# A change to a kernel

A Trainium2 kernel in raw Bass. Each change is traced through the code before it is run; then its result is given, and at the end why.

## The inputs

The reference program's inputs, by name, type and shape:

~~~text
x: float32 [32, 128, 128]
ctx_768: float32 [32, 128, 96]
mask_BxS2_bk0: bool [32, 128]
L0_attn_Wq: float32 [128, 128]
L0_attn_bq: float32 [128]
L0_attn_Wk: float32 [128, 128]
L0_attn_bk: float32 [128]
L0_attn_Wv: float32 [128, 128]
L0_attn_bv: float32 [128]
L0_attn_Wo: float32 [128, 128]
L0_attn_bo: float32 [128]
L0_xattn_Wq: float32 [128, 128]
L0_xattn_bq: float32 [128]
L0_xattn_Wk: float32 [96, 128]
L0_xattn_bk: float32 [128]
L0_xattn_Wv: float32 [96, 128]
L0_xattn_bv: float32 [128]
L0_xattn_Wo: float32 [128, 128]
L0_xattn_bo: float32 [128]
L0_ffn_router_w: float32 [128, 8]
L0_ffn_router_b: float32 [8]
L0_ffn_routed_w1: float32 [8, 128, 64]
L0_ffn_routed_w3: float32 [8, 128, 64]
L0_ffn_routed_w2: float32 [8, 64, 128]
L0_ffn_shared_w1: float32 [2, 128, 64]
L0_ffn_shared_w3: float32 [2, 128, 64]
L0_ffn_shared_w2: float32 [2, 64, 128]
L1_attn_W_attn: float32 [128, 384]
L1_attn_b_attn: float32 [384]
L1_attn_W_proj: float32 [128, 128]
L1_attn_b_proj: float32 [128]
L1_xattn_ln_x_g: float32 [96]
L1_xattn_ln_x_b: float32 [96]
L1_xattn_ln_l_g: float32 [128]
L1_xattn_ln_l_b: float32 [128]
L1_xattn_qn_g: float32 [64]
L1_xattn_kn_g: float32 [64]
L1_xattn_Wq: float32 [128, 128]
L1_xattn_Wkv: float32 [256, 96]
L1_xattn_Wlkv: float32 [256, 128]
L1_xattn_Wo: float32 [128, 128]
L1_xattn_bo: float32 [128]
L1_ffn_router_w: float32 [128, 8]
L1_ffn_router_b: float32 [8]
L1_ffn_w1: float32 [8, 128, 512]
L1_ffn_b1: float32 [8, 512]
L1_ffn_w2: float32 [8, 512, 128]
L1_ffn_b2: float32 [8, 128]
~~~

## The kernel

This version passes the check below. Parts that the changes do not touch are left out, as marked.

~~~python
from contextlib import ExitStack
import math
import numpy as np
import concourse.bass as bass
from concourse import mybir
F32, F32R, U8, I32 = mybir.dt.float32, mybir.dt.float32r, mybir.dt.uint8, mybir.dt.int32
BF16 = mybir.dt.bfloat16
ACT, ALU, AX = mybir.ActivationFunctionType, mybir.AluOpType, mybir.AxisListType
P = 128
B, D, DC = 32, 128, 96
H, DH = 16, 8
GB = 4
NG = B // GB
GT = GB * P
E0 = 8
W_FFN0 = 3 * (E0 // 2 + 1) * P + E0
U = 4
LN_EPS = 1e-5
RMS_EPS = 1e-8
CLAMP = 1e4
MASKED = -1e30
HIDDEN = -2.0 ** 99
E1, F1 = 8, 512
C1 = F1 // P
W_LATENT = 6 * P
TB = 2
TT = TB * P
MOST = B * P // TT
N_TILES = 2 * B * P // TT + E1 - 1
ROW = P + 2
EARLY_UNITS, EARLY_GROUPS = 3, 6
N_EARLY = (2 * EARLY_GROUPS * GB * P - E1 * (TT - 1)) // TT
BLANKS = 4
N_ROUTED = -(-((E1 - 1) * B * P + N_TILES * TT) // (P * BLANKS)) * P * BLANKS
NOWHERE = 1 << 20
AW = ["q", "q2", "k", "k2", "v", "o"]
ATT = {"self": 0, "cross": 1, "causal": 2}
N_WEIGHTS = 3 * len(AW) * P
COL_LATENT = 3 * 4
COL_V0 = COL_LATENT + 6
COL_RELU = COL_V0 + 1
COL_ROUTER1 = COL_RELU + E1 * (C1 + 1)
N_COLS = COL_ROUTER1 + E1
N_ROWS_R = 4 * P
R_LATENT = 3 * P
R_VALUES = N_ROWS_R
R_ROUTER0 = R_VALUES + 3 * P
# ... lines 48 to 54 stand in the diff
C_DIAG = N_CONST_R
C_SLOT = C_DIAG + 4
C_ROPE = C_SLOT + 4
C_TURN = C_ROPE + 2 * P
C_TURN_COL = C_TURN + 2 * P
C_EARLIER = C_TURN_COL + 2
C_HEAD = C_EARLIER + E0 * E0
C_DESCEND = C_HEAD + 2
C_FILL = C_DESCEND + E1
C_REGION = C_FILL + MOST
C_TILE = C_REGION + E1
C_TILE_ROW = C_TILE + N_TILES
C_HOME = C_TILE_ROW + N_TILES
N_CONST = C_HOME + 2 * B
PHASE_SEMS = 70
def phase_semaphores(nc, ctx, phase, kind):
    numbers = sorted(nc.free_semaphores)[-2 * PHASE_SEMS:]
    own, other = (numbers[i * PHASE_SEMS:(i + 1) * PHASE_SEMS] for i in (phase % 2, 1 - phase % 2))
    def maker(kind, free):
        def sem(name):
            return ctx.enter_context(nc.semaphore(f"{kind}_{name}", num=next(free)))
        return sem
    return maker(kind, iter(own)), range(other[0], other[-1] + 1), maker("next_" + kind, iter(other))
def batch_columns(tile, it, n):
    return tile[:, bass.ds(it * (8 * P) + n * P, P)]
def load_setup(nc, x, weights, cols, rows, consts, later, sb, sem, ready, routed):
    with ExitStack() as ctx:
        staged = ctx.enter_context(nc.sbuf_tensor("staged_consts", [P, N_CONST_R], F32))
        staged_w = ctx.enter_context(nc.sbuf_tensor("staged_weights", [P, N_WEIGHTS], F32))
        block = ctx.enter_context(nc.Block())
        consts_in, weights_in, rows_in, x_in = sem("consts_in"), sem("weights_in"), sem("rows_in"), sem("x_in")
        split, ones_zero, blank_made = sem("weights_hi_done"), sem("ones_zero"), sem("blank_made")
        turned, values_zero = sem("weights_turned"), sem("values_zero")
        @block.sync
        def _(sp):
# ... lines 90 to 92 left out
            sp.dma_start(staged[:, :], consts[:, 0:N_CONST_R]).then_inc(consts_in, 16)
# ... lines 94 to 97 left out
                load_group(sp, G, ready["x"])
            for name, tile, src in later:
                sp.dma_start(sb[tile][:, :], src).then_inc(ready[name], 16)
            sp.wait_ge(blank_made, 2)
            sp.dma_start(routed.rearrange("(p n r) c -> p n (r c)", p=P, r=BLANKS),
                         sb["blank"][:, :, :].rearrange("p r c -> p (r c)").unsqueeze(1)
                         .broadcast_to([P, N_ROUTED // (P * BLANKS), BLANKS * ROW])).then_inc(ready["blank"], 16)
            sp.wait_ge(x_in, 32)
        @block.gpsimd
        def _(pool):
            pool.memset(sb["head_ones"][:, :, :], 0.0).then_inc(ones_zero, 1)
            pool.memset(sb["blank"][:, :, :], 0.0).then_inc(blank_made, 1)
            pool.wait_ge(blank_made, 1)
            pool.memset(sb["blank"][:, :, P].bitcast(I32), NOWHERE).then_inc(blank_made, 1)
            for m in sb["maxes"]:
                pool.memset(m[:, :], 0.0)
            for v in sb["v"]:
                pool.memset(v[:, :, :, :], 0.0)
            for v in sb["v_sums"]:
                pool.memset(v[:, :, :, :], 0.0).then_inc(values_zero, 1)
            pool.wait_ge(ones_zero, 1)
            for j in range(U):
                pool.memset(sb["head_ones"][:, j, DH * j:DH * (j + 1)], 1.0)
            pool.wait_ge(values_zero, 2)
            for v in sb["v_sums"]:
                for j in range(U):
                    pool.memset(v[:, :, j:H:U, HALF * (j % 2) + DH], 1.0)
        @block.scalar
        def _(act):
            act.dma_start(sb["const"][:, :], consts[:, N_CONST_R:N_CONST]).then_inc(rows_in, 16)
            act.dma_start(sb["cols"][:, :], cols).then_inc(rows_in, 16)
            act.dma_start(sb["rows"][:, :], rows).then_inc(rows_in, 16)
            w_out = weights.rearrange("p (a n c) -> p a n c", n=len(AW), c=P)[:, :, AW.index("o"), :]
            act.dma_start(sb["w_out"][:, :].rearrange("p (a c) -> p a c", c=P), w_out).then_inc(rows_in, 16)
            act.wait_ge(consts_in, 16)
# ... lines 133 to 139 stand in the diff
            dve.wait_ge(rows_in, 64)
            table = lambda c, n: sb["const"][:, c - N_CONST_R:c - N_CONST_R + n]
            made = 0
            for name in "qk":
                c = (ATT["causal"] * len(AW) + AW.index(name)) * P
                w, partner = staged_w[:, c:c + P], staged_w[:, c + P:c + 2 * P]
                c = ATT["causal"] * 4 + AW.index(name)
                bias, partner_bias = sb["cols"][:, c:c + 1], sb["cols"][:, c + 1:c + 2]
                dve.tensor_tensor(w, w, table(C_TURN, P), ALU.mult).then_inc(turned, 1)
                dve.tensor_tensor(partner, partner, table(C_TURN + P, P), ALU.mult).then_inc(turned, 1)
                dve.tensor_tensor(bias, bias, table(C_TURN_COL, 1), ALU.mult).then_inc(turned, 1)
                dve.tensor_tensor(partner_bias, partner_bias, table(C_TURN_COL + 1, 1), ALU.mult).then_inc(turned, 1)
                made += 4
                dve.wait_ge(turned, made)
                dve.tensor_tensor(w, w, partner, ALU.add).then_inc(turned, 1)
                dve.tensor_tensor(bias, bias, partner_bias, ALU.add).then_inc(turned, 1)
                made += 2
            dve.wait_ge(turned, made)
            dve.tensor_copy(sb["w_hi"][:, :], staged_w[:, :]).then_inc(split, 1)
            dve.tensor_copy(sb["rows_hi"][:, :], sb["rows"][:, 0:N_ROWS_R]).then_inc(split, 1)
            dve.wait_ge(split, 2)
            dve.tensor_tensor(sb["w_lo"][:, :], staged_w[:, :], sb["w_hi"][:, :].bitcast(F32), ALU.subtract)
            dve.tensor_tensor(sb["rows_lo"][:, :], sb["rows"][:, 0:N_ROWS_R], sb["rows_hi"][:, :].bitcast(F32), ALU.subtract)
HALF = 16
ONE_PASS = ("self", "causal")
ORDERS = {
    "self": {
        "PE": "T s0 f0 m y f1 q^5 s1 k^6 x^7 w k2^6 q2^5 v^4",
        "ACT": "ln^7 m e0 qh^3 xh^7 kh^5 e1",
        "DVE": "m0 a q^5 mo^10 k^6 m1 xl^7 n v^4 k2^6 q2^5",
        "POOL": "qt^3 bo^6 rs^8 kl^2 km2 kt^4 q1 ql^2 q0",
    },
    "cross": {
        "PE": "T s0 k^3 m y x^4 f0 w q^3 f1 s1 c^4 v^3",
# ... lines 174 to 177 left out
    "causal": {
        "PE": "s0 k^5 T m y f0 s1 x^6 f1 w q^5 v^4",
# ... lines 180 to 183 left out
    "latent": {
        "PE": "T+0 m+0 K+2 w-1 y-2 f+0 L^-9 Z^-11 R^-10 P+5 C^10 o-1 s+2 X^9",
# ... lines 186 to 190 left out
def attention(nc, phase, kinds, sb, bank, context=None, x_ready=None):
# ... lines 192 to 204 left out
    def rows(G, at):
        c = at + ATT[of_group(G)] * P
        return sb["rows"][:, c:c + P]
    cr, hidden = sb["const_r"], sb["hidden"]
    c_rope = C_ROPE - N_CONST_R
    cos, sin = sb["const"][:, c_rope:c_rope + P], sb["const"][:, c_rope + P:c_rope + 2 * P]
    slots = sb["const"][:, U:2 * U]
# ... lines 212 to 218 left out
    S, T = bank[:, 0:2 * GT], bank[:, 2 * GT:6 * GT]
    OM, PB = bank[:, 6 * GT:7 * GT], bank[:, 7 * GT:8 * GT]
    HEADS = OM[:, 0:2 * P]
    def s_bank(u):
        return S[:, (u % 2) * GT:(u % 2 + 1) * GT].rearrange("p (j k) -> p j k", j=U)
    def t_bank(u):
        return T[:, u * GT:(u + 1) * GT]
    AHEAD = {"T": 0, "f0": 0, "f1": 0, "y": -2, "s0": 2, "s1": 2, "m": 1, "w": -1, "e0": 0, "e1": 0, "x0": 0, "x1": 0,
             "m0": 2, "m1": 2, "n": -1, "a": -2, "mc": 1, "q0": 1, "q1": 1, "km2": 2, "km": 3}
    def steps(engine):
        for n in range(-10, NBT + 2):
            found = []
            for number, k in enumerate(kinds):
                order = ORDERS[k][engine].split()
                for place, step in enumerate(order):
# ... lines 234 to 249 left out
    turns, sums = count("POOL", ("kt", "qt")), count("DVE", ("ks", "qs"))
    with ExitStack() as ctx:
        def buf(name, shape, dt=F32):
            return ctx.enter_context(nc.sbuf_tensor(f"{kinds[0]}_{name}", shape, dt))
# ... lines 254 to 268 left out
        q_hi_m = [buf(f"q_hi_m{j}", [P, U, P], F32R) for j in range(2)]
        q_lo_m = [buf(f"q_lo_m{j}", [P, U, P], F32R) for j in range(2)]
        k_hi_m = [buf(f"k_hi_m{j}", [P, U, P], F32R) for j in range(2)]
        neg_max = [buf(f"neg_max{j}", [P, GT], F32R) for j in range(2)]
        probs = [buf(f"probs{j}", [P, U, U, P]) for j in range(2)]
        recip = [buf(f"recip{j}", [P, P]) for j in range(2)]
        o_t = [buf(f"o_t{j}", [P, P]) for j in range(2)]
        by_query, shares = buf("by_query", [P, H, HALF]), buf("shares", [P, H, DH])
        per_query = buf("per_query", [P, H])
        x_transposed, c_transposed, projected = sem("x_transposed"), sem("c_transposed"), sem("projected")
        scored, keyed, shifted = sem("scored"), sem("keyed"), sem("shifted")
        max_transposed, weighted, out_projected = sem("max_transposed"), sem("weighted"), sem("out_projected")
        x_hi_done, c_hi_done, xn_done = sem("x_hi_done"), sem("c_hi_done"), sem("xn_done")
        hi_done, exp_done, neg_max_done = sem("hi_done"), sem("exp_done"), sem("neg_max_done")
        stats_done, mean_done, passed = sem("stats_done"), sem("mean_done"), sem("passed")
        pb_read = sem("pb_read")
        max_done, clipped = sem("max_done"), sem("clipped")
        recip_done, heads_done, x_kept = sem("recip_done"), sem("heads_done"), sem("x_kept")
        heads_read, shares_done = sem("heads_read"), sem("shares_done")
        power_done, var_done, rstd_made, rstd_done = (sem("power_done"), sem("var_done"), sem("rstd_made"),
                                                      sem("rstd_done"))
        full_done, lo_done, k_masked, q_masked = sem("full_done"), sem("lo_done"), sem("k_masked"), sem("q_masked")
        max_clipped, biased, lo_summed = sem("max_clipped"), sem("biased"), sem("lo_summed")
        ctx_loaded, keys_summed, keys_rounded = sem("ctx_loaded"), sem("keys_summed"), sem("keys_rounded")
        block = ctx.enter_context(nc.Block())
        B0 = kinds.index("cross") * B if "cross" in kinds else NBT
        G0 = B0 // GB
        def rows_of(u):
            return slice(32 * u, 32 * u + 32)
        def batch_cols(n):
            return slice((n % GB) * P, (n % GB + 1) * P)
        def parts_of(G):
            return max(rounded["kh", G], rounded["qh", G]), max(remainders["kl", G], remainders["ql", G])
        @block.tensor
        def _(pe):
            def split_matmul(out, l, r):
                pe.matmul(out, l[0], r[0], start=True, stop=False)
                pe.matmul(out, l[0], r[1], start=False, stop=False)
                return pe.matmul(out, l[1], r[0], start=False, stop=True)
# ... lines 308 to 323 stand in the diff
                    pe.wait_ge(k_masked, n + 1)
                if 2 * n + pair > 0:
# ... lines 326 to 332 stand in the diff
                mm.then_inc(scored, 1)
            def key_scores(n):
                causal, clip = kind(n) == "causal", kind(n) == "cross"
                pe.wait_ge(q_masked, 2 * n + 2)
                if n > 0:
                    pe.wait_ge(exp_done, 2 * n)
# ... lines 339 to 345 stand in the diff
                              start=not causal, stop=False)
                for u in range(U):
                    pe.matmul(out[u], k_hi[rows_of(u), batch_cols(n)], q_lo[rows_of(u), :, :], start=False, stop=False)
                for u in range(U):
                    mm = pe.matmul(out[u], k_lo[rows_of(u), batch_cols(n)], q_hi[rows_of(u), :, :],
                                   start=False, stop=clip)
                    if clip and u % 2 == 1:
                        mm.then_inc(keyed, 1)
            def shift(n, pair):
                clip = kind(n) == "cross"
                if pair == 0:
                    pe.wait_ge(neg_max_done, n + 1)
                if clip:
                    pe.wait_ge(clipped, 2 * (n - B0) + pair + 1)
                for u in (2 * pair, 2 * pair + 1):
                    mm = pe.matmul(t_bank(u), cr[rows_of(u), C_ONES + u * P:C_ONES + (u + 1) * P],
                                   neg_max[n % 2][rows_of(u), :], start=False, stop=True, skip_group_check=clip)
                mm.then_inc(shifted, 1)
            def transpose_max(n):
                if kind(n) == "cross":
                    pe.wait_ge(max_clipped, n - B0 + 1)
                else:
                    pe.wait_ge(max_done, 2 * n + 2)
                if n > 0:
                    pe.wait_ge(neg_max_done, n)
                heads_free(n - 2)
                for j in range(U):
                    mm = pe.transpose(OM[:, j * P:(j + 1) * P], maxes[n % 2][:, j * P:(j + 1) * P], sb["ident"][:, :])
                mm.then_inc(max_transposed, 1)
            def weigh(n):
                pe.wait_ge(exp_done, 2 * n + 2)
                heads_free(n)
                pe.wait_ge(neg_max_done, min(n + 3, NBT))
                pe.wait_ge(pb_read, pb_uses["v", n // GB])
                if one_pass(n):
                    out = HEADS.rearrange("p (t a c) -> p t a c", a=2, c=32)
                    for j in range(U):
                        for u in range(U):
                            mm = pe.matmul(out[rows_of(u), :, j // 2, :], V_SUMS[(n // GB) % 2][:, n % GB, U * u + j, :],
# ... lines 385 to 388 left out
                for of, c in ((lambda u, j: V[(n // GB) % 2][:, n % GB, U * u + j, :], 0),
                              (lambda u, j: head_ones[:, j, :], P)):
                    for j in range(U):
                        for u in range(U):
                            mm = pe.matmul(OM[rows_of(u), c:c + P], of(u, j), probs[n % 2][:, u, j, :],
                                           start=j == 0, stop=j == U - 1)
# ... lines 395 to 416 left out
            def project(name, G):
# ... lines 418 to 421 left out
                if name == "v":
                    for b in range(GB):
                        cols = slice(b * P, (b + 1) * P)
# ... lines 425 to 428 left out
            for step, i in steps("PE"):
                if step == "T":
# ... lines 431 to 448 left out
        def _(act):
            def exps(n, pair):
# ... lines 451 to 453 left out
                act.activation(probs[n % 2][:, 2 * pair:2 * pair + 2, :, :].rearrange("p u j q -> p (u j q)"),
                               T[:, 2 * pair * GT:(2 * pair + 2) * GT], ACT.Exp, scale=scale).then_inc(exp_done, 1)
            def copy_neg_max(n):
# ... lines 457 to 459 left out
                act.activation(neg_max[n % 2][:, :], OM, ACT.Copy).then_inc(neg_max_done, 1)
# ... lines 461 to 469 left out
            def hi_of(G, i):
# ... lines 471 to 476 left out
                act.activation(kq_hi[i][G % 2][:, :], full[i][:, :], ACT.Copy).then_inc(hi_done, 1)
# ... lines 478 to 485 left out
            def round_inputs(G):
                act.wait_ge(x_transposed, G + 1)
                act.activation(x_hi[:, :], PB, ACT.Copy).then_inc(x_hi_done, 1)
            def round_context(G):
                act.wait_ge(c_transposed, G - G0 + 1)
                act.activation(c_hi[:, :], PB[0:DC, :], ACT.Copy).then_inc(c_hi_done, 1)
# ... lines 492 to 506 left out
            if "cross" in kinds:
                act.wait_ge(keys_summed, NG)
                act.activation(sb["key_hi"][:, :], sb["key_sums"][:, :], ACT.Copy).then_inc(keys_rounded, 1)
        @block.vector
        def _(dve):
            def head_max(n, pair):
# ... lines 513 to 516 left out
                dve.tensor_reduce(out.rearrange("p j u -> p u j"), S.rearrange("p (u j k) -> p u j k", u=2, j=U),
                                  AX.X, ALU.max, negate=True).then_inc(max_done, 1)
            def clip_scores(n, pair):
                dve.wait_ge(keyed, 2 * (n - B0) + pair + 1)
                t = T[:, 2 * pair * GT:(2 * pair + 2) * GT]
                dve.tensor_scalar(t, t, CLAMP / scale, -CLAMP / scale, ALU.min, ALU.max).then_inc(clipped, 1)
            def normalise(n):
                dve.wait_ge(weighted, n + 1)
                if one_pass(n):
# ... lines 526 to 533 left out
                    dve.tensor_tensor(shares[:, :, :], by_query[:, :, 0:DH],
                                      per_query[:, :].unsqueeze(2).broadcast_to([P, H, DH]), ALU.mult).then_inc(shares_done, 1)
# ... lines 536 to 545 left out
            def rotate(name, G):
# ... lines 547 to 551 left out
                dve.scalar_tensor_tensor(dst[:, :, :], PB.rearrange("p (b t) -> p b t", t=P), bias(G, name),
                                         (sin if second else cos).unsqueeze(1).broadcast_to([P, GB, P]),
                                         ALU.add, ALU.mult).then_inc(pb_read, 1)
            def values(G):
# ... lines 556 to 558 left out
                for j in range(U):
                    at = lambda x: x.rearrange("p (u j d) -> p u j d", u=U, j=U)[:, :, j, :]
                    tile, c = (V_SUMS, HALF * (j % 2)) if of_group(G) in ONE_PASS else (V, DH * j)
                    op = dve.tensor_tensor(tile[G % 2][:, :, j:H:U, c:c + DH],
                                           PB.rearrange("p (b u j d) -> p b u j d", b=GB, u=U, j=U)[:, :, :, j, :],
                                           at(rows(G, R_VALUES)).unsqueeze(1).broadcast_to([P, GB, U, DH]), ALU.add)
# ... lines 565 to 623 left out
        def _(pool):
# ... lines 625 to 637 left out
            def add_bias(G):
                pool.wait_ge(xn_done, G + 1)
                x = x_group(G)
                pool.tensor_tensor(x, x, rows(G, 0).unsqueeze(1).broadcast_to([P, GB, P]), ALU.add).then_inc(biased, 1)
# ... lines 642 to 657 left out
            def mask(n, out, src, done):
                pool.tensor_tensor(out[n % 2][:, :, :],
                                   src[(n // GB) % 2][:, batch_cols(n)].bitcast(F32).unsqueeze(1).broadcast_to([P, U, P]),
                                   slots.unsqueeze(2).broadcast_to([P, U, P]), ALU.mult).then_inc(done, 1)
            def mask_keys(n):
# ... lines 663 to 665 left out
                mask(n, k_hi_m, kq_hi[KEY], k_masked)
            def mask_queries(n, part):
# ... lines 668 to 670 left out
                if part == 0:
                    mask(n, q_hi_m, kq_hi[QUERY], q_masked)
                else:
                    mask(n, q_lo_m, kq_lo[QUERY], q_masked)
# ... lines 675 to 718 left out
def gated_experts(nc, phase, sb, ps, ready):
# ... lines 720 to 723 left out
    table = lambda c, n: sb["const"][:, c - N_CONST_R:c - N_CONST_R + n]
    first_wins = table(C_DESCEND, E0).unsqueeze(1).broadcast_to([P, GB, E0])
# ... lines 726 to 730 left out
    NH = 3
    with ExitStack() as ctx:
        def buf(name, shape, dt=F32):
            return ctx.enter_context(nc.sbuf_tensor(f"ffn0_{name}", shape, dt))
# ... lines 735 to 747 left out
        total, two = buf("total", [P, GB]), buf("two", [P, 2, GB])
# ... lines 749 to 754 left out
        hidden = [buf(f"hidden{i}", [P, GT]) for i in range(NH)]
# ... lines 756 to 779 left out
        def columns(it, G, b=0, width=GT):
            return X[:, bass.ds(it * (2 * GT) + G * GT + b * P, width)]
        def hidden_of(n, k):
            return hidden[k % 2] if k < NB - 1 else hidden[2]
        @block.tensor
        def _(pe):
# ... lines 786 to 791 left out
            def xs(n, cols=slice(0, GT)):
# ... lines 793 to 805 left out
            def spread_gate(it, n, k):
# ... lines 807 to 812 left out
                sel = cr[0:2 * E0, C_PAIR + k * P:C_PAIR + (k + 1) * P]
# ... lines 814 to 838 left out
            def spread_mean(G):
# ... lines 840 to 846 left out
                for b in range(GB):
                    n = GB * G + b
                    mm = pe.matmul(out[:, b * P:(b + 1) * P], v_mean[:, n:n + 1].broadcast_to([P, P]), w_out,
                                   start=True, stop=True)
                mm.then_inc(y_spread, 1)
            def make_logits(it, n):
# ... lines 853 to 857 left out
                for b in range(GB):
                    mm = split_matmul(LG[:, b * E0:(b + 1) * E0], xs(n, slice(b * P, (b + 1) * P)), weight(WU, E0))
# ... lines 860 to 903 left out
        def _(act):
            def copy(out, src, done):
                act.activation(out, src, ACT.Copy).then_inc(done, 1)
# ... lines 907 to 976 left out
        def _(dve):
# ... lines 978 to 991 left out
            def by_expert(x):
                return x.unsqueeze(2).broadcast_to([P, GB, E0])
            def route(it, n, steps):
                base = RS * n
                for s in steps:
# ... lines 997 to 1006 left out
                    if s == 0:
                        op = dve.tensor_tensor(of, LG[:, 0:GB * E0].rearrange("p (b e) -> p b e", e=E0),
                                               router_b.unsqueeze(1).broadcast_to([P, GB, E0]), ALU.add)
# ... lines 1010 to 1030 left out
                    elif s == 16:
                        op = dve.tensor_tensor(shares[:, :, :, :], one_hot[:, :, :, :],
                                               two[:, :, :].unsqueeze(3).broadcast_to([P, 2, GB, E0]), ALU.mult)
# ... lines 1034 to 1041 left out
            def choose(G):
                columns_of = slice(G * GT, (G + 1) * GT)
# ... lines 1044 to 1050 left out
                dve.copy_predicated(X[:, columns_of], flag[:, :].broadcast_to([P, GT]), before).then_inc(chosen, 1)
# ... lines 1052 to 1168 left out
def relu_experts(nc, ctx, sem, sb, ps, w, b2, routed, returned, out, listed_early, listed, spare):
# ... lines 1170 to 1173 left out
    def buf(name, shape, dt=F32):
        return ctx.enter_context(nc.sbuf_tensor(f"relu_{name}", shape, dt))
# ... lines 1176 to 1180 left out
    s_hi, s_lo = ([buf(f"s_{part}{i}", [P, TT], F32R) for i in range(2)] for part in ("hi", "lo"))
    w_hi, w_lo = ([buf(f"w_{part}{i}", [P, F1], F32R) for i in range(2)] for part in ("hi", "lo"))
    hidden = [buf(f"hidden{i}", [P, TT]) for i in range(C1)]
# ... lines 1184 to 1195 left out
    def load_back(queue, k):
        rows = returned[k * B * P:(k + 1) * B * P, :].rearrange("(p b) d -> p (b d)", p=P)
        for H in range(NG // 2):
            part = slice(2 * H * GT, 2 * (H + 1) * GT)
            queue.dma_start(back[k][:, part], rows[:, part]).then_inc(back_in[H], 16)
# ... lines 1201 to 1204 left out
    def tensor(pe):
# ... lines 1206 to 1212 left out
        def up(t, c):
# ... lines 1214 to 1219 left out
            of, out = slice(c * P, (c + 1) * P), HT[i % 2][:, 0:TT]
# ... lines 1221 to 1223 left out
        def down(t, c):
# ... lines 1225 to 1228 left out
            for b in range(TB):
                mm = pe.matmul(YT[t % 2][b][:, 0:P], hidden[i % C1][:, b * P:(b + 1) * P],
# ... lines 1231 to 1244 left out
    def scalar(act):
        def rectify(t, c, r):
# ... lines 1247 to 1250 left out
            act.activation(hidden[i % C1][:, :], HT[i % 2][:, 0:TT], ACT.Relu,
                           bias=sb["cols"][:, bass.ds(r + (COL_RELU + c), 1)]).then_inc(hidden_done, 1)
        def round_slots(t):
# ... lines 1254 to 1256 left out
            act.activation(s_hi[t % 2][:, :], TI[:, 0:TT], ACT.Copy).then_inc(s_hi_done, 1)
# ... lines 1258 to 1272 left out
    def vector(dve):
# ... lines 1274 to 1287 left out
        def weigh(t):
# ... lines 1289 to 1299 left out
            dve.tensor_tensor(y[t % NY][:, :, :], whole[t % 2],
                              slots[t % NX][:, :, P + 1].unsqueeze(2).broadcast_to([P, TB, P]), ALU.mult)\
# ... lines 1302 to 1330 left out
    def sync(sp, early_rows_written, rows_written):
        def load_weights(t):
            at = sp.value_load(tile_w[0:1, t:t + 1], min_val=0, max_val=(E1 - 1) * P)
            if t >= NW:
                sp.wait_ge(y_summed, C1 * (t - NW + 1))
            sp.dma_start(w_tile[t % NW][:, :], w[bass.ds(at, P), :]).then_inc(w_in[t % NW], 16)
# ... lines 1337 to 1362 left out
def latent_attention(nc, phase, sb, ps, t, ready, routed, returned, out):
    kc, HL, DL = DC, 2, D // 2
    X = sb["x"]
    TR, PL, PC, KT, S, T, O, M = ps
# ... lines 1367 to 1375 left out
    table = lambda c, n: sb["const"][:, c - N_CONST_R:c - N_CONST_R + n]
    earlier = table(C_EARLIER, E1 * E1).rearrange("p (a b) -> p a b", b=E1)
    fills = table(C_FILL, MOST).unsqueeze(1).broadcast_to([P, E1, MOST])
    tile_no, tile_row = table(C_TILE, N_TILES), table(C_TILE_ROW, N_TILES)
    region = table(C_REGION, E1)
    home = table(C_HOME, 2 * B).rearrange("p (k b) -> p k b", k=2)
    router = sb["cols"][:, COL_ROUTER1:COL_ROUTER1 + E1]
    UNITS = [range(2 * u, 2 * u + 2) for u in range(NG // 2 - 1)] + [range(NG - 2, NG - 1), range(NG - 1, NG)]
    LAST = {GB * groups[-1] + GB - 1: u for u, groups in enumerate(UNITS)}
    ROUTE, PLACE = 17, 6
# ... lines 1386 to 1410 left out
    with ExitStack() as ctx:
        def buf(name, shape, dt=F32):
            return ctx.enter_context(nc.sbuf_tensor(f"latent_{name}", shape, dt))
# ... lines 1414 to 1449 left out
        one_hot, both = buf("one_hot", [P, 2, PB, E1]), buf("both", [P, PB, E1], F32R)
# ... lines 1451 to 1492 left out
        tiles = relu_experts(nc, ctx, tile_sem, sb, ps, t["w_ffn1"], t["b2_ffn1"], routed, returned, out, listed_early, listed,
                             (mask_rows, kq, unit))
        tiles_tensor, tiles_scalar, tiles_vector, tiles_gpsimd, tiles_sync = tiles
        block = ctx.enter_context(nc.Block())
        def split_parts(tiles, n):
            cols = slice((n % GB) * P, (n % GB + 1) * P)
# ... lines 1499 to 1507 left out
        def by_expert(x, u):
            return x.unsqueeze(2).broadcast_to([P, batches(u), E1])
# ... lines 1510 to 1524 left out
        def _(pe):
# ... lines 1526 to 1545 left out
            def make_logits(u):
                pe.wait_ge(x_t_done, UNITS[u][-1] + 1)
                turn(pe, "L", u)
                for i, G in enumerate(UNITS[u]):
# ... lines 1550 to 1553 left out
            def count_earlier(u):
# ... lines 1555 to 1559 left out
                for b, start, end in [(0, 1, n), (0, n, n + 1)] + [(b, b + 1, n + 1) for b in range(1, n)]:
                    mm = pe.matmul(TR[:, start * E1:end * E1].rearrange("p (b e) -> p b e", e=E1),
                                   cr[:, C_FULL:C_FULL + P],
                                   both[:, b, :].unsqueeze(1).broadcast_to([P, end - start, E1]),
# ... lines 1564 to 1581 left out
            def scores(n):
# ... lines 1583 to 1585 left out
                for h in range(HL):
                    pe.matmul(S[:, h * 2 * P:(h + 1) * 2 * P], q_hi[n % 4][:, h * P:(h + 1) * P], k_hi[n % 4][:, :],
                              start=True, stop=False)
                    mm = pe.matmul(S[:, h * 2 * P + P:(h + 1) * 2 * P], ident_r,
                                   mask_rows[:, n * P:(n + 1) * P].bitcast(F32R), start=False, stop=True)
                mm.then_inc(scored, 1)
            def key_scores(n):
# ... lines 1593 to 1597 left out
                for i in range(2):
                    keys = slice(i * P, (i + 1) * P)
                    split_matmul(T[:, i * 2 * P:(i + 1) * 2 * P], (k_hi[n % 4][:, keys], k_lo[n % 4][:, keys]), q,
# ... lines 1601 to 1605 left out
            def shift(n):
                pe.wait_ge(neg_max_done, n + 1)
                for i in range(2):
                    mm = pe.matmul(T[:, i * 2 * P:(i + 1) * 2 * P], cr[:, C_FULL:C_FULL + P],
# ... lines 1610 to 1632 left out
            for step, i in steps("PE"):
                if step in ("X", "C"):
                    transpose_inputs(step, i)
                else:
                    {"P": project, "K": transpose_keys, "s": scores, "T": key_scores, "m": transpose_max, "f": shift,
# ... lines 1638 to 1647 left out
        def _(act):
            def copy_kq(n):
# ... lines 1650 to 1653 left out
                act.activation(kq[n % 2][:, 0:2 * P], PL[:, 0:2 * P], ACT.Copy).then_inc(kq_done, 1)
                act.activation(kq[n % 2][:, 2 * P:3 * P], PC[:, 0:P], ACT.Copy).then_inc(kq_done, 1)
# ... lines 1656 to 1660 left out
            def copy_values(n):
# ... lines 1662 to 1664 left out
                for i, src in ((1, PC[:, P:2 * P]), (0, PL[:, 2 * P:3 * P])):
                    act.activation(v[n % 8][:, i, :, 0:DL], src.rearrange("p (h d) -> p h d", h=HL), ACT.Copy)\
                        .then_inc(v_done, 1)
            def exps(n):
# ... lines 1669 to 1671 left out
                act.activation(probs[n % 2][:, 0, :], T[:, 0:2 * P], ACT.Exp, scale=DL ** -0.5).then_inc(exp_done, 1)
                act.activation(probs[n % 2][:, 1, :], T[:, 2 * P:4 * P], ACT.Exp, scale=DL ** -0.5,
                               bias=mask_cols[:, n:n + 1]).then_inc(exp_done, 1)
            def key_hi(n):
# ... lines 1676 to 1678 left out
                act.activation(k_hi[n % 4][:, :], KT[:, P:3 * P], ACT.Copy).then_inc(k_hi_done, 1)
                act.activation(q_hi[n % 4][:, :], q_heads[:, :, :].rearrange("p h q -> p (h q)"), ACT.Copy)\
# ... lines 1681 to 1692 left out
            def input_hi(name, G):
# ... lines 1694 to 1697 left out
                act.activation(out[G % 2][:, :], src[:, :], ACT.Copy).then_inc(hi_done, 1)
# ... lines 1699 to 1721 left out
            def repeat_rows(G):
                act.wait_ge(rows_made, G + 1)
                act.activation(rows[G % 4][:, 1, :, 0:P], rows[G % 4][:, 0, :, 0:P], ACT.Copy).then_inc(repeated, 1)
            def keep_rows(G):
# ... lines 1726 to 1728 left out
                act.activation(x_t[G % 2][:, :], TR[:, :], ACT.Copy).then_inc(x_t_done, 1)
# ... lines 1730 to 1735 left out
            def copy_heads(n):
# ... lines 1737 to 1739 left out
                act.activation(o_t[n % 2][:, :], M[:, 0:P], ACT.Copy).then_inc(o_t_done, 1)
# ... lines 1741 to 1755 left out
        def _(dve):
# ... lines 1757 to 1787 left out
            def normalise(n):
# ... lines 1789 to 1792 left out
                dve.tensor_tensor(unit[n % 2][:, :, :].rearrange("p a (h d) -> p (a h) d", d=DL),
                                  kq[n % 2][:, :].rearrange("p (h d) -> p h d", d=DL),
                                  inverse[:, :].unsqueeze(2).broadcast_to([P, 3 * HL, DL]), ALU.mult)\
                    .then_inc(unit_done, 1)
            def split_heads(n):
# ... lines 1798 to 1800 left out
                dve.tensor_tensor(q_heads[:, :, :], KT[:, 0:P].unsqueeze(1).broadcast_to([P, HL, P]),
                                  head_gamma[:, :].unsqueeze(2).broadcast_to([P, HL, P]), ALU.mult)\
                    .then_inc(q_heads_done, 1)
            def largest(n):
# ... lines 1805 to 1807 left out
                dve.tensor_reduce(maxes[:, 0:HL], S[:, :].rearrange("p (h k) -> p h k", h=HL), AX.X, ALU.max,
# ... lines 1809 to 1813 left out
            def spread_max(n):
# ... lines 1815 to 1817 left out
                dve.tensor_tensor(neg_max[:, :, :], M[:, 0:P].unsqueeze(1).broadcast_to([P, HL, P]),
                                  diag.unsqueeze(2).broadcast_to([P, HL, P]), ALU.mult).then_inc(neg_max_done, 1)
            def divide(n):
# ... lines 1821 to 1827 left out
                dve.tensor_tensor(heads[:, :, :], o[:, :, 0:DL], recip[:, :].unsqueeze(2).broadcast_to([P, HL, DL]),
# ... lines 1829 to 1853 left out
            def route(u):
                at, n = ROUTE * u, batches(u)
                first_wins = table(C_DESCEND, E1).unsqueeze(1).broadcast_to([P, n, E1])
                def step(k):
                    if at + k - 1 > 0:
                        dve.wait_ge(routed_step, at + k - 1)
                dve.wait_ge(logits_made, u + 1)
                step(1)
                dve.tensor_tensor(of_unit(logits, u), TR[:, 0:n * E1].rearrange("p (b e) -> p b e", e=E1),
                                  router_b.unsqueeze(1).broadcast_to([P, n, E1]), ALU.add).then_inc(routed_step, 1)
                for k, of in enumerate((logits, rest)):
# ... lines 1865 to 1892 left out
            def set_gates(u):
                at, n = ROUTE * u, batches(u)
                dve.wait_ge(second_done, u + 1)
                dve.wait_ge(routed_step, at + 14)
                dve.tensor_scalar(total[:, 0:n], e_second[:, 0:n], 1.0, None, ALU.add).then_inc(routed_step, 1)
                dve.wait_ge(routed_step, at + 15)
# ... lines 1899 to 1901 left out
                dve.wait_ge(routed_step, at + 16)
                dve.tensor_tensor(gates[:, 1, 0:n], e_second[:, 0:n], gates[:, 0, 0:n], ALU.mult).then_inc(routed_step, 1)
                dve.wait_ge(routed_step, at + 17)
                for i, G in enumerate(UNITS[u]):
                    rows_free(dve, G)
                    mine = slice(i * GB, (i + 1) * GB)
                    dve.tensor_copy(rows[G % 4][:, :, :, P + 1], gates[:, :, mine]).then_inc(labelled, 1)
                    dve.tensor_copy(rows[G % 4][:, :, :, P].bitcast(I32), home[:, :, G * GB:(G + 1) * GB])\
                        .then_inc(labelled, 1)
            def set_places(u):
                at, n = PLACE * u, batches(u)
                dve.wait_ge(counted, u + 1)
                dve.wait_ge(placed, at) if u > 0 else dve.wait_ge(setup_steps, SETUP)
                dve.tensor_tensor(of_unit(ranked, u), TR[:, 0:n * E1].rearrange("p (b e) -> p b e", e=E1),
                                  base[:, :].unsqueeze(1).broadcast_to([P, n, E1]), ALU.add).then_inc(placed, 1)
                dve.wait_ge(placed, at + 1)
# ... lines 1918 to 1920 left out
                dve.wait_ge(placed, at + 3)
                dve.tensor_reduce(place[:, :, 0:n], chosen[:, :, 0:n, :], AX.X, ALU.add).then_inc(placed, 1)
                dve.tensor_tensor(base[:, :], base[:, :], TR[:, n * E1:(n + 1) * E1], ALU.add).then_inc(placed, 1)
                dve.wait_ge(placed, at + 4)
# ... lines 1925 to 1928 left out
                if u == EARLY_UNITS - 1:
                    dve.wait_ge(placed, at + PLACE)
                    dve.tensor_copy(base_early[:, :], base[:, :]).then_inc(early_step, 1)
                    list_early_tiles()
            def list_early_tiles():
                now = slice(0, N_EARLY)
# ... lines 1935 to 1940 left out
                dve.tensor_tensor(fill[:, :, :], n_rows[:, :].unsqueeze(2).broadcast_to([P, E1, MOST]), fills, ALU.is_ge)\
# ... lines 1942 to 1945 left out
                dve.tensor_tensor(tiles_of[:, :, :], earlier, n_full[:, :].unsqueeze(1).broadcast_to([P, E1, E1]), ALU.mult)\
# ... lines 1947 to 1950 left out
                firsts = first_tile[:, :].unsqueeze(1).broadcast_to([P, N_EARLY, E1])
                dve.tensor_tensor(at_or_after[:, now, :], tile_no[:, now].unsqueeze(2).broadcast_to([P, N_EARLY, E1]), firsts,
# ... lines 1953 to 1973 left out
            def list_tiles():
                n = PLACE * len(UNITS)
                left, late = N_TILES - N_EARLY, slice(N_EARLY, N_TILES)
# ... lines 1977 to 1982 left out
                dve.tensor_tensor(fill[:, :, :], n_rows[:, :].unsqueeze(2).broadcast_to([P, E1, MOST]), fills, ALU.is_gt)\
# ... lines 1984 to 1989 left out
                dve.tensor_tensor(tiles_of[:, :, :], earlier, n_left[:, :].unsqueeze(1).broadcast_to([P, E1, E1]),
# ... lines 1991 to 1996 left out
                dve.tensor_tensor(at_or_after[:, late, :], tile_no[:, late].unsqueeze(2).broadcast_to([P, left, E1]),
                                  first_tile[:, :].unsqueeze(1).broadcast_to([P, left, E1]), ALU.is_ge).then_inc(placed, 1)
# ... lines 1999 to 2004 left out
                dve.tensor_tensor(at_or_after[:, late, :], at_or_after[:, late, :],
                                  rise[:, :].unsqueeze(1).broadcast_to([P, left, E1]), ALU.mult).then_inc(placed, 1)
# ... lines 2007 to 2038 left out
        def _(pool):
# ... lines 2040 to 2056 left out
            def add_bias(G):
                pool.wait_ge(x_normal, G + 1)
                x = X[:, G * GT:(G + 1) * GT].rearrange("p (b d) -> p b d", d=P)
                pool.tensor_tensor(x, x, bo.unsqueeze(1).broadcast_to([P, GB, P]), ALU.add).then_inc(biased, 1)
# ... lines 2061 to 2125 left out
                    sp.wait_ge(scattered[i], SENT * len(range(i, NG, 4)))
            def early_rows_written(sp):
                for i in range(4):
                    sp.wait_ge(scattered[i], SENT * len(range(i, EARLY_GROUPS, 4)))
            tiles_sync(sp, early_rows_written, rows_written)
def decoder(nc, t, out):
    with ExitStack() as ctx:
        def buf(name, shape, dt=F32):
            return ctx.enter_context(nc.sbuf_tensor(name, shape, dt))
        def sem(name):
            return ctx.enter_context(nc.semaphore(name))
        sb = {
            "x": buf("x_all", [P, B * D]),
            "const_r": buf("const_r", [P, N_CONST_R], F32R),
            "ident": buf("ident", [P, P]),
            "const": buf("const", [P, N_CONST - N_CONST_R]),
            "cols": buf("cols", [P, N_COLS]),
            "rows": buf("rows", [P, N_ROWS]),
            "rows_hi": buf("rows_hi", [P, N_ROWS_R], F32R),
            "rows_lo": buf("rows_lo", [P, N_ROWS_R], F32R),
        }
        sb["mask_by_row"] = buf("mask_by_row", [P, B * P], U8)
        sb["mask_by_col"] = buf("mask_by_col", [P, B], U8)
        sb["raw_xattn1"] = buf("raw_xattn1", [P, W_LATENT])
        bank = ctx.enter_context(nc.psum_tensor("bank", [P, 8 * GT], F32))[:, :]
        ps = [bank[:, i * GT:(i + 1) * GT] for i in range(8)]
        ready = {name: sem(f"{name}_weights_in") for name in ("x", "blank", "ffn0", "xattn1")}
        routed = nc.dram_tensor("routed", (N_ROUTED, ROW), F32, kind="Internal").ap()
        returned = nc.dram_tensor("returned", (2 * B * P, D), F32, kind="Internal").ap()
        sb["blank"] = buf("blank", [P, BLANKS, ROW])
        with ExitStack() as early:
            def buf(name, shape, dt=F32):
                return early.enter_context(nc.sbuf_tensor(name, shape, dt))
            sb.update({
# ... lines 2160 to 2166 stand in the diff
                "head_ones": buf("head_ones", [P, U, 32]),
                "maxes": [buf(f"maxes{i}", [P, U * (P + 1)]) for i in range(2)],
            })
            load_setup(nc, t["x"], t["weights"], t["cols"], t["rows"], t["consts"],
                       [("ffn0", "raw_ffn0", t["w_ffn0"]), ("xattn1", "raw_xattn1", t["w_xattn1"]),
                        ("xattn1", "mask_by_row", t["mask_by_row"]), ("xattn1", "mask_by_col", t["mask_by_col"])],
                       sb, sem, ready, routed)
            with ExitStack() as kept:
                sb["x_before"] = kept.enter_context(nc.sbuf_tensor("x_before", [P, B * D], F32))
                sb["key_sums"] = kept.enter_context(nc.sbuf_tensor("key_sums", [DC, B], F32))
                sb["lo_sums"] = kept.enter_context(nc.sbuf_tensor("lo_sums", [P, 2 * NG], F32))
                sb["zeros"] = kept.enter_context(nc.sbuf_tensor("zeros", [P, 2 * NG], F32))
                for part in ("key_hi", "key_lo"):
                    sb[part] = kept.enter_context(nc.sbuf_tensor(part, [DC, B], F32R))
                attention(nc, 0, ("self", "cross"), sb, bank, t["ctx_768"], ready["x"])
                gated_experts(nc, 1, sb, ps, ready)
            attention(nc, 2, ("causal",), sb, bank)
        for name in ("tile_src", "tile_w", "tile_b"):
            sb[name] = ctx.enter_context(nc.sbuf_tensor(name, [P, N_TILES], I32))
        latent_attention(nc, 3, sb, ps, t, ready, routed, returned, out)
def shape_constants():
    c = np.zeros((P, N_CONST), np.float32)
    eye = np.eye(P, dtype=np.float32)
    c[:, C_ID:C_ID + P] = eye
    for u in range(U):
        c[32 * u:32 * u + 32, C_ONES + u * P:C_ONES + (u + 1) * P] = 1.0
        for g in range(U):
            c[32 * u + g, C_DIAG + g] = 1.0
            c[32 * u + DH * g:32 * u + DH * (g + 1), C_SLOT + g] = 1.0
    e = np.arange(E0)
    c[:, C_EARLIER:C_EARLIER + E0 * E0] = (e[None, :] < e[:, None]).astype(np.float32).reshape(1, -1)
    for h in range(2):
        c[h * P // 2:(h + 1) * P // 2, C_HEAD + h] = 1.0
    c[:, C_BEFORE:C_BEFORE + P] = np.triu(np.ones((P, P), np.float32), 1)
    c[:, C_FULL:C_FULL + P] = 1.0
    c[:, C_DESCEND:C_DESCEND + E1] = E1 - np.arange(E1)
    c[:, C_FILL:C_FILL + MOST] = TT * np.arange(MOST)
    c[:, C_REGION:C_REGION + E1] = B * P * np.arange(E1)
    c[:, C_TILE:C_TILE + N_TILES] = np.arange(N_TILES)
    c[:, C_TILE_ROW:C_TILE_ROW + N_TILES] = TT * np.arange(N_TILES) - B * P
    c[:, C_HOME:C_HOME + 2 * B] = (P * B * np.arange(2)[:, None] + np.arange(B)[None, :]).reshape(1, -1) + B * np.arange(P)[:, None]
    for k in range(E0 // 2):
        c[[2 * k, E0 + 2 * k], C_PAIR + k * P:C_PAIR + k * P + P // 2] = 1.0
# ... lines 2210 to 2216 stand in the diff
                c[i * share:(i + 1) * share, at:at + P] = table[part * share:(part + 1) * share]
            at += P
    rate = (np.float32(1.0) / np.float32(10000.0) ** (np.arange(0, DH, 2, dtype=np.float32) / np.float32(DH)))
    ch = np.arange(D)
    angle = (rate[ch % (DH // 2)][:, None] * np.arange(P, dtype=np.float32)[None, :]).astype(np.float32)
    sign = np.where(ch % DH < DH // 2, -1, 1).astype(np.float32)[:, None]
    c[:, C_ROPE:C_ROPE + P] = np.cos(angle)
    c[:, C_ROPE + P:C_ROPE + 2 * P] = sign * np.sin(angle)
    angle = (rate[ch % DH // 2] * (ch // DH).astype(np.float32)).astype(np.float32)
    sign = np.where(ch % 2 == 0, -1, 1).astype(np.float32)
    for n, table in enumerate((np.cos(angle), sign * np.sin(angle))):
        c[:, C_TURN + n * P:C_TURN + (n + 1) * P] = table[None, :]
        c[:, C_TURN_COL + n] = table
    return c
def packed(i):
    ch = np.arange(D)
    half = ch // DH * DH + (ch % DH + DH // 2) % DH
    pair = ch ^ 1
    rows_of = lambda v: np.broadcast_to(v, (P, len(v)))
    pad = lambda w: np.concatenate([w, np.zeros((P - len(w),) + w.shape[1:], w.dtype)])
    wq, wk, wv, wo = (i["L0_attn_" + n].T for n in ("Wq", "Wk", "Wv", "Wo"))
    bq, bk = i["L0_attn_bq"], i["L0_attn_bk"]
    w = [wq, wq[:, half], wk, wk[:, half], wv, wo]
    cols = [bq, bq[half], bk, bk[half]]
    bo, bv = [i["L0_attn_bo"]], [i["L0_attn_bv"]]
    xq, xk, xv, xo = (i["L0_xattn_" + n] for n in ("Wq", "Wk", "Wv", "Wo"))
    w += [xq, xq, pad(xk), pad(xk), pad(xv), xo]
    cols += [i["L0_xattn_bq"]] * 2 + [i["L0_xattn_bk"]] * 2
    bo += [i["L0_xattn_bo"]]
    bv += [i["L0_xattn_bv"]]
    q, k, v = (i["L1_attn_W_attn"][:, n * D:(n + 1) * D] for n in range(3))
    bq, bk, bv1 = (i["L1_attn_b_attn"][n * D:(n + 1) * D] for n in range(3))
    w += [q, q[:, pair], k, k[:, pair], v, i["L1_attn_W_proj"]]
    cols += [bq, bq[pair], bk, bk[pair]]
# ... lines 2251 to 2257 left out
    w_xattn1 = np.concatenate([xa["Wq"].T, xa["Wlkv"].T, pad(xa["Wkv"].T), xa["Wo"].T], 1)
    mask = i["mask_BxS2_bk0"]
    cols += [c for e in range(E1) for c in [*i["L1_ffn_b1"][e].reshape(C1, P), i["L1_ffn_b2"][e]]]
    cols += list(i["L1_ffn_router_w"].T)
# ... lines 2262 to 2264 left out
        both = np.concatenate([i["L0_ffn_routed_" + routed], i["L0_ffn_shared_" + shared]])
# ... lines 2266 to 2269 left out
    return {
        "w_xattn1": w_xattn1,
        "mask_by_row": rows_of(mask.reshape(-1)), "mask_by_col": mask.T,
        "w_ffn0": w_ffn0, "w_ffn1": w_ffn1, "b2_ffn1": rows_of(i["L1_ffn_b2"].reshape(-1)),
# ... lines 2274 to 2276 left out
        "rows": np.concatenate([rows_of(r) for r in rows], 1),
# ... lines 2278 to 2292 left out
~~~

## The check

Each version is built for the chip and then run in the instruction-level simulator with its race detector on. The run must end, and the outputs must be finite and agree with the reference within bounds. A version can fail by a data race, a semaphore race, a deadlock, NaN or inf, wrong values, a read of memory that it has not written, or a refusal by the build. The simulator fills memory that was never written with NaN and refuses most reads of bytes that still belong to an earlier tile.

## Change 1, to the kernel above

~~~diff
--- before.py
+++ after.py
@@ -48,7 +48,7 @@
 R_ROUTER1 = R_ROUTER0 + E0
 N_ROWS = R_ROUTER1 + E1
 C_ID, C_ONES, C_MASK = 0, P, 5 * P
-C_PAIR = C_MASK + 6 * P
+C_PAIR = C_MASK + 8 * P
 C_BEFORE = C_PAIR + (E0 // 2) * P
 C_FULL = C_BEFORE + P
 N_CONST_R = C_FULL + P
@@ -133,7 +133,7 @@
             act.activation(sb["const_r"][:, :], staged[:, :], ACT.Copy)
             act.activation(sb["ident"][:, :], staged[:, C_ID:C_ID + P], ACT.Copy)
             act.activation(sb["hidden"][:, 0:P], staged[:, C_ID:C_ID + P], ACT.Copy)
-            act.activation(sb["hidden"][:, P:7 * P], staged[:, C_MASK:C_MASK + 6 * P], ACT.Copy)
+            act.activation(sb["hidden"][:, P:9 * P], staged[:, C_MASK:C_MASK + 8 * P], ACT.Copy)
         @block.vector
         def _(dve):
             dve.wait_ge(weights_in, 16)
@@ -308,16 +308,21 @@
             def heads_free(n):
                 if n > 0:
                     pe.wait_ge(heads_read if one_pass(n - 1) else heads_done, n)
-            def hide(banks, mask):
-                share = P // len(banks)
-                for part in range(len(banks)):
-                    at = mask + part * P
-                    for i, out in enumerate(banks):
-                        mine = slice(i * share, (i + 1) * share)
-                        pe.matmul(out.rearrange("p (j q) -> p j q", j=U)[:, :, part * share:(part + 1) * share],
-                                  hidden[mine, at:at + P],
-                                  hidden[mine, i * share:(i + 1) * share].unsqueeze(1)
-                                  .broadcast_to([share, U, share]), start=part == 0, stop=False)
+            def hide_scores(units):
+                for part in range(U):
+                    at = P + part * P
+                    for u in units:
+                        pe.matmul(s_bank(u)[:, :, 32 * part:32 * part + 32], hidden[rows_of(u), at:at + P],
+                                  hidden[rows_of(u), 32 * u:32 * u + 32].unsqueeze(1).broadcast_to([32, U, 32]),
+                                  start=part == 0, stop=False)
+            def hide_keys():
+                for part in range(U):
+                    at = 5 * P + part * P
+                    for i in range(U):
+                        mine = slice(32 * i, 32 * i + 32)
+                        pe.matmul(t_bank(i).rearrange("p (j q) -> p j q", j=U)[:, :, 32 * part:32 * part + 32],
+                                  hidden[mine, at:at + P], hidden[mine, 32 * i:32 * i + 32].unsqueeze(1)
+                                  .broadcast_to([32, U, 32]), start=part == 0, stop=False)
             def scores(n, pair):
                 causal = kind(n) == "causal"
                 if pair == 0:
@@ -326,7 +331,7 @@
                     pe.wait_ge(max_done, 2 * n + pair)
                 units = (2 * pair, 2 * pair + 1)
                 if causal:
-                    hide([S[:, u * GT:(u + 1) * GT] for u in range(2)], P)
+                    hide_scores(units)
                 for u in units:
                     mm = pe.matmul(s_bank(u), kq_hi[QUERY][(n // GB) % 2][rows_of(u), batch_cols(n)],
                                    k_hi_m[n % 2][rows_of(u), :, :], start=not causal, stop=True)
@@ -339,7 +344,7 @@
                 g = (n // GB) % 2
                 k_hi, k_lo, q_hi, q_lo = kq_hi[KEY][g], kq_lo[KEY][g], q_hi_m[n % 2], q_lo_m[n % 2]
                 if causal:
-                    hide([t_bank(u) for u in range(U)], 3 * P)
+                    hide_keys()
                 out = [t_bank(u).rearrange("p (j q) -> p j q", j=U) for u in range(U)]
                 for u in range(U):
                     pe.matmul(out[u], k_hi[rows_of(u), batch_cols(n)], q_hi[rows_of(u), :, :],
@@ -2160,7 +2165,7 @@
                 "w_hi": buf("w_hi", [P, N_WEIGHTS], F32R),
                 "w_lo": buf("w_lo", [P, N_WEIGHTS], F32R),
                 "w_out": buf("w_out", [P, 3 * P]),
-                "hidden": buf("hidden", [P, 7 * P], BF16),
+                "hidden": buf("hidden", [P, 9 * P], BF16),
                 "raw_ffn0": buf("raw_ffn0", [P, W_FFN0]),
                 "v": [buf(f"values{i}", [P, GB, H, 32]) for i in range(2)],
                 "v_sums": [buf(f"values_sums{i}", [P, GB, H, 32]) for i in range(2)],
@@ -2210,7 +2215,7 @@
         c[[2 * k + 1, E0 + 2 * k + 1], C_PAIR + k * P + P // 2:C_PAIR + (k + 1) * P] = 1.0
     hidden = np.triu(np.ones((P, P), np.float32), 1) * np.float32(HIDDEN)
     at = C_MASK
-    for table, parts in ((hidden.T, 2), (hidden, 4)):
+    for table, parts in ((hidden.T, 4), (hidden, 4)):
         share = P // parts
         for part in range(parts):
             for i in range(parts):
~~~

### Trace

1. The diff, hunk by hunk.
 - Constants: `C_PAIR = C_MASK + 8 * P` moves C_PAIR, C_BEFORE, C_FULL and N_CONST_R up by 256 columns, along with everything counted from N_CONST_R.
 - `load_setup`: the ScalarE copy fills `hidden` columns P:9P from staged C_MASK:C_MASK+8P.
 - `hide` becomes `hide_scores(units)` (S banks) and `hide_keys()` (T banks).
 - `scores` calls `hide_scores(units)`; `key_scores` calls `hide_keys()`.
 - `sb["hidden"]` grows to [P, 9P] BF16.
 - `shape_constants`: `hidden.T` is cut into 4 parts, not 2.
 No semaphore is added or removed.

2. Column arithmetic. C_MASK = 640, so C_PAIR = 640 + 1024 = 1664, C_BEFORE = 2176, C_FULL = 2304, N_CONST_R = 2432. Does the generator fill exactly the gap? It starts at `at = C_MASK` and does `at += P` once per part. That is 4 parts for `hidden.T` (640 to 1152) and 4 for `hidden` (1152 to 1664), ending at C_PAIR. The C_PAIR, C_BEFORE and C_FULL tables are written through their names, so they move along. Readers of the non-rounded table subtract N_CONST_R (`c - N_CONST_R`, `C_ROPE - N_CONST_R`), and `slots = sb["const"][:, U:2 * U]` is C_SLOT - N_CONST_R = 4, unchanged. This closes with no stale offset in the printed lines.

3. Who writes the new bytes of `hidden`? `consts[:, 0:N_CONST_R]` is loaded into `staged`, now 2432 wide; `act.wait_ge(consts_in, 16)` precedes the copies. Columns 0:P take the identity. Columns P:9P take 1024 columns, matching 8P on both sides. The largest column read is in `hide_keys`, part 3: 5P + 3P = 8P, to 9P, which is the end of the buffer. In `hide_scores`, part 3 reads 4P to 5P. The two ranges do not overlap, and both are written. The values 0, 1 and -2^99 are exact in BF16. The copy into `hidden` is in the same place as before, inside the setup `Block`, and gains no separate reader in that block.

4. Layout of a part. The generator writes `c[i * share:(i + 1) * share, at:at + P] = table[part * share:(part + 1) * share]` with share = 32. So each group of 32 partitions, 0-31 up to 96-127, holds a copy of rows 32*part to 32*part+31 of the table. The old score mask had two copies of 64 rows. `hide_scores` takes only `rows_of(u)`, 32 partitions. Does group u hold the needed rows for every u? Yes, since i runs 0 to 3.

5. Values of `hide_scores`. For u = 2, part 1: the stationary operand is partitions 64-95, columns 2P:3P, that is `hidden.T` rows 32-63. The moving operand is partitions 64-95, columns 64:96 of the identity, a 32x32 identity repeated over U. A matmul gives lhsT.T @ rhs, so out[m, j, 32 + q] = hidden.T[32 + q, m] = hidden[m, 32 + q]. With `np.triu(..., 1)` that is -2^99 where the key index exceeds the partition, the query. In `scores` the stationary operand is the query block and the moving one the masked keys, so partitions are queries and columns keys. The first part (0:32) and last (96:128) follow likewise. The causal mask is right.

6. Shapes. `s_bank(u)` is already rearranged to [P, 4, 128]; its slice is [128, 4, 32], 128 columns. The moving operand is `[32, 32]` unsqueezed and broadcast to [32, 4, 32]. K = 32 on both sides, at the same start partition 32u; the output starts at partition 0 and stays in one bank. Stationary is [32, 128]. Both operands are BF16 in SBUF and the output is fp32 in PSUM. For u = 3 the start partition is 96, and the Trainium skill, in TensorE: Matmul & The Clock Gate, lists 0/32/64/96 as tile starts. Legal.

7. Accumulation bits. Does part 1 to 3 with `start=False` add to stale data? Part 0 is `start=True`; the PSUM page of the Trainium skill states that such a matmul clears the bits of the whole 2 KiB bank over the quadrants it writes. M = 128, so all four quadrants. Part 0 sets bits for columns 0:32 of each j; parts 1 to 3 address disjoint columns whose bits are clear, so they overwrite. After part 3 all 512 columns are set, and the score matmul, `start=not causal` = False, adds everywhere. Interleaving over u is harmless if the two units use different banks: pair 0 uses u = 0, 1 in banks 0, 1; pair 1 uses u = 2, 3 in banks 2 % 2 = 0 and 1. No other unit's start falls in a live group.

8. Row tiles. Could two row tiles write one bank at once, which the PSUM page warns of? In pair 0 bank 0 is written by tile 0 only (four mask matmuls and the score matmul on `rows_of(0)`), and bank 1 by tile 1 only. In pair 1 bank 0 is written by tile 2 only. Between pairs stands `pe.wait_ge(max_done, 2 * n + pair)`: for n = 0, pair 1 it waits for 1; for n = 1, pair 0 for 2. `head_max` raises `max_done` after its `tensor_reduce` over S, itself after the `scored` matmuls. That wait precedes `hide_scores`, so the previous pair's writes and reads are complete. The former form put 64-row tiles and 32-row tiles in one bank; the new one keeps one row tile per bank and pair, which narrows the exposure.

9. Does `scored` still cover the mask matmuls? `mm.then_inc(scored, 1)` sits on the last score matmul, and the TensorE page states that matmuls complete in program order. The mask matmuls come earlier in the queue. Covered.

10. `hide_keys`. Old call: 4 banks, share 32, mask at 3P. New: i = 0..3, mask at 5P, because the first table now takes 4P after the identity. For part 2, i = 1: partitions 32-63, columns 7P:8P, `hidden` rows 64-95; out[m, j, 64 + q] = hidden[64 + q, m], nonzero where the key m exceeds the query 64 + q. T has keys on partitions and queries in columns, so right. Bank i is written by row tile i, the same tile that the key matmuls and `shift` use for `t_bank(u)`. The wait `pe.wait_ge(exp_done, 2 * n)` still stands before it.

11. Names. `rows_of` and `s_bank` are defined before these functions are called, and `hidden = sb["hidden"]` is unchanged. The printed code has no remaining caller of `hide`. The later `hidden` of the experts are separate local names.

12. Space. Growth is 1024 B in `const_r`, 512 B in `hidden`, and 1024 B in the temporary `staged_consts`, per partition. During setup the permanent buffers come to about 47 KB, the early ones about 67 KB and staging about 19 KB, so no pressure there. In the attention phases the printed buffers reach about 168 KB of about 208 KiB, but some allocations (lines 254 to 268 and most latent ones) are left out, so the total cannot be formed. A refusal for space remains a residual possibility.

13. Weighing. The riskiest new access is `hide_scores` on units 2 and 3 into the S banks that units 0 and 1 used; `pe.wait_ge(max_done, 2 * n + pair)` closes it. The moved mask columns agree between generator, copy and readers. No fault was met; the only open point is the unformed SBUF total. The forecast is a pass.

Verdict before the run: it passes the check (chance of passing: 91 in 100).

### Result

The version passed the check. It also gave the right result on a Trainium2 chip.

## Why change 1 passed

A near version failed with a data race:

~~~text
PsumBankConflict: PSUM bank conflict (core 0): PE WRITE(bank) and the earlier PE WRITE(bank) both use PSUM bank 0, partitions 0-31, and nothing orders them: the earlier instruction is PE instruction #4131 and engine PE is only synchronized with PE instructions through #4118. PSUM collision: two Tensor Engine matmuls from different row tiles (stationary operands at SBUF partitions 0 and 64, tiling mode 32x128) write the same PSUM bank quadrant (partitions 0-127 and 0-127) without ordering. The PE array runs different row tiles of one tiling mode concurrently; on trn2 this is NRT error 1004 (PSUM_COLLISION) at 4 or more fp32 columns per matmul and silently wrong sums at 1-2 columns.
[cut]
~~~

From that version to this one:

~~~diff
--- before.py
+++ after.py
@@ -309,13 +309,11 @@
                 if n > 0:
                     pe.wait_ge(heads_read if one_pass(n - 1) else heads_done, n)
-            def hide_scores():
-                for part in range(0, U, 2):
-                    for i in range(U):
-                        mine, out = slice(32 * i, 32 * i + 32), S[:, (i % 2) * GT:(i % 2 + 1) * GT]
-                        c = 32 * (part + i // 2)
-                        at = P + (part + i // 2) * P
-                        pe.matmul(out.rearrange("p (j q) -> p j q", j=U)[:, :, c:c + 32], hidden[mine, at:at + P],
-                                  hidden[mine, 32 * i:32 * i + 32].unsqueeze(1).broadcast_to([32, U, 32]),
-                                  start=part == 0 and i < 2, stop=False, skip_group_check=i >= 2)
+            def hide_scores(units):
+                for part in range(U):
+                    at = P + part * P
+                    for u in units:
+                        pe.matmul(s_bank(u)[:, :, 32 * part:32 * part + 32], hidden[rows_of(u), at:at + P],
+                                  hidden[rows_of(u), 32 * u:32 * u + 32].unsqueeze(1).broadcast_to([32, U, 32]),
+                                  start=part == 0, stop=False)
             def hide_keys():
                 for part in range(U):
@@ -334,5 +332,5 @@
                 units = (2 * pair, 2 * pair + 1)
                 if causal:
-                    hide_scores()
+                    hide_scores(units)
                 for u in units:
                     mm = pe.matmul(s_bank(u), kq_hi[QUERY][(n // GB) % 2][rows_of(u), batch_cols(n)],
~~~

The place where it could most easily have broken is the mask written into the S banks. `hide_scores(units)` uses `hidden[rows_of(u), at:at + P]` with `s_bank(u)`, so in pair 0 row tiles 0 and 1 write banks 0 and 1, and in pair 1 tiles 2 and 3 do. Each bank has one row tile per pair, and the score matmul uses the same `rows_of(u)`. Between pairs stands `pe.wait_ge(max_done, 2 * n + pair)`.

The near version looped `for i in range(U)` and wrote `S[:, (i % 2) * GT:(i % 2 + 1) * GT]`, so tiles 0 and 2 both wrote bank 0 within one call, with no wait between them. The message names bank 0, stationary operands at partitions 0 and 64, mode 32x128, and an earlier #4131 with PE synchronized only through #4118. The pair is likely two mask matmuls with i = 0 and i = 2.

The deciding rule is in the message and on the PSUM page: different row tiles of one tiling mode may run at once and must not write one bank quadrant unordered. The kernel before the change put 64-row masks and 32-row scores in one bank, from different tiling modes, so the rule did not catch it.

The trace in hindsight. The forecast was right. Step 8 decided it: one row tile per bank and pair, with `max_done` between pairs. The sums of steps 2 and 12 recount: 2432 columns for N_CONST_R, and about 47, 67, 19 and 168 KB. Step 8 rests on left-out lines of `head_max` for its wait on `scored`; step 12 could not form the SBUF total. The passing build settles the space doubt, and the race detector's silence supports the order that step 8 assumed.

To carry over. When matmuls of a mask or partial sum are split into smaller row tiles, list for each PSUM bank which row tiles of the same tiling mode write it between two waits; more than one unordered tile on a bank quadrant is a collision.
